# A change to a kernel

A Trainium2 kernel in raw Bass. Each change is traced through the code before it is run; then its result is given, and at the end why.

## The inputs

The reference program's inputs, by name, type and shape:

~~~text
x: float32 [4, 512, 128]
ctx_1024: float32 [4, 77, 128]
mask_BxS2_bf0: bool [4, 77]
L0_attn_Wq: float32 [128, 128]
L0_attn_bq: float32 [128]
L0_attn_Wk: float32 [128, 128]
L0_attn_bk: float32 [128]
L0_attn_Wv: float32 [128, 128]
L0_attn_bv: float32 [128]
L0_attn_Wo: float32 [128, 128]
L0_attn_bo: float32 [128]
L0_xattn_Q_W: float32 [128, 128]
L0_xattn_K_W: float32 [128, 128]
L0_xattn_V_W: float32 [128, 128]
L0_ffn_wqkv: float32 [2, 128, 1536]
L0_ffn_q_scale: float32 [2, 64]
L0_ffn_k_scale: float32 [2, 64]
L0_ffn_wo: float32 [2, 512, 128]
L0_ffn_ln_g: float32 [2, 128]
L0_ffn_ln_b: float32 [2, 128]
L0_ffn_w1: float32 [2, 128, 682]
L0_ffn_b1: float32 [2, 682]
L0_ffn_w2: float32 [2, 341, 128]
L0_ffn_b2: float32 [2, 128]
L1_attn_Wq: float32 [16, 8, 8]
L1_attn_Wk: float32 [16, 8, 8]
L1_attn_Wv: float32 [16, 8, 8]
L1_attn_W_O: float32 [128, 128]
L1_xattn_Wk: float32 [128, 128]
L1_xattn_Wv: float32 [128, 128]
L1_xattn_bv: float32 [128]
L1_xattn_Wq: float32 [128, 128]
L1_xattn_bq: float32 [128]
L1_xattn_Wo: float32 [128, 128]
L1_xattn_bo: float32 [128]
L1_ffn_gate_W: float32 [128, 8]
L1_ffn_gate_b: float32 [8]
L1_ffn_W1: float32 [8, 128, 256]
L1_ffn_b1: float32 [8, 256]
L1_ffn_W2: float32 [8, 256, 128]
L1_ffn_b2: float32 [8, 128]
L1_ffn_ln_gamma: float32 [128]
L1_ffn_ln_beta: float32 [128]
L2_attn_Wq: float32 [128, 128]
L2_attn_Wk: float32 [128, 128]
L2_attn_Wv: float32 [128, 128]
L2_attn_Wo: float32 [128, 128]
L2_attn_bo: float32 [128]
L2_attn_wk_comp: float32 [16]
L2_attn_wv_comp: float32 [16]
L2_attn_pe: float32 [16, 128]
L2_attn_Wg: float32 [128, 3]
L2_attn_bg: float32 [3]
L2_xattn_W: float32 [128, 128]
L2_xattn_b: float32 [128]
L2_xattn_D: float32 [1, 128]
L2_ffn_w_gate: float32 [128, 8]
L2_ffn_w_noise: float32 [128, 8]
L2_ffn_Wd: float32 [8, 128, 64]
L2_ffn_bd: float32 [8, 64]
L2_ffn_Wu: float32 [8, 64, 128]
L2_ffn_bu: float32 [8, 128]
L3_attn_ln_w: float32 [128]
L3_attn_ln_b: float32 [128]
L3_attn_in_proj_w: float32 [128, 512]
L3_attn_in_proj_b: float32 [512]
L3_attn_conv_w: float32 [256, 4]
L3_attn_conv_b: float32 [256]
L3_attn_x_proj_w: float32 [256, 96]
L3_attn_dt_proj_w: float32 [64, 256]
L3_attn_dt_proj_b: float32 [256]
L3_attn_A_log: float32 [256, 16]
L3_attn_D: float32 [256]
L3_attn_out_proj_w: float32 [256, 128]
L3_attn_out_proj_b: float32 [128]
L3_xattn_in_proj_weight: float32 [384, 128]
L3_xattn_in_proj_bias: float32 [384]
L3_xattn_out_proj_weight: float32 [128, 128]
L3_xattn_out_proj_bias: float32 [128]
L3_xattn_lambda_q1: float32 [4]
L3_xattn_lambda_k1: float32 [4]
L3_xattn_lambda_q2: float32 [4]
L3_xattn_lambda_k2: float32 [4]
L3_ffn_w_gate: float32 [512, 128]
L3_ffn_w_up: float32 [512, 128]
L3_ffn_w_down: float32 [128, 512]
~~~

## The kernel

This version passes the check below. Parts that the changes do not touch are left out, as marked.

~~~python
from collections import Counter
import numpy as np
import concourse.bass as bass
from concourse import mybir
F32 = mybir.dt.float32
BF16 = mybir.dt.bfloat16
U32 = mybir.dt.uint32
U8 = mybir.dt.uint8
ALU = mybir.AluOpType
ACT = mybir.ActivationFunctionType
AX = mybir.AxisListType
P = 128
B = 4
T = 512
D = 128
NT = T // P
S2 = 77
NEG = -1.0e30
FAR = -(2.0 ** 100)
# ... lines 20 to 40 left out
def rotary_tables():
    half = np.arange(0, F0_HD, 2, dtype=np.float32)
# ... lines 43 to 55 left out
def rope_tables():
# ... lines 57 to 60 left out
    pair = (f % A2_HD) // 2
    c, s = np.cos(a)[:, pair].T, np.sin(a)[:, pair].T
    return c, s * np.where(f % 2 == 0, -1.0, 1.0)[:, None]
def halfwords(a):
    bits = np.ascontiguousarray(a, np.float32).view(np.uint32) >> 16
    return np.ascontiguousarray(bits[:, 0::2] | (bits[:, 1::2] << 16)).view(np.float32)
def constants():
# ... lines 68 to 98 left out
    c["a2_seen"] = np.where(np.concatenate(seen, 1), 0.0, NEG)
    c["query_id"] = q[:, None] + 32 * np.arange(A2_J)[None, :]
    i, j = (p % 32)[:, None], np.arange(4)[None, :]
    c["submap"] = np.where(i < 16, i // 4 == j, i == 16 + j)
    c = {k: np.ascontiguousarray(v, np.float32) for k, v in c.items()}
    j, q = np.arange(F0_WIN)[None, :], (p % F0_WIN)[:, None]
    own, before = j <= q, j >= q
# ... lines 106 to 112 stand in the diff
def blockdiag(w):
    out = np.zeros((D, D), w.dtype)
    for h in range(w.shape[0]):
        out[8 * h:8 * h + 8, 8 * h:8 * h + 8] = w[h]
    return out
def term_places():
    out = np.zeros((4, 32, 2, 2, 3, P), np.float32)
    for pair in range(2):
# ... lines 121 to 152 left out
def segments(a):
    c = constants()
    seg = {}
# ... lines 156 to 164 left out
    seg["l0_xattn"] = [("x0_wq", a["L0_xattn_Q_W"].T), ("x0_wk", a["L0_xattn_K_W"].T), ("x0_wv", a["L0_xattn_V_W"].T)]
# ... lines 166 to 172 left out
               (f"f0_w1{l}", a["L0_ffn_w1"][l]),
               (f"f0_b1a{l}", column(a["L0_ffn_b1"][l][:F0_HID])), (f"f0_b1g{l}", column(a["L0_ffn_b1"][l][F0_HID:])),
               (f"f0_w2{l}", chunks(a["L0_ffn_w2"][l])), (f"f0_b2{l}", rows(a["L0_ffn_b2"][l]))]
# ... lines 176 to 182 stand in the diff
    seg["l1_xattn"] = [("x1_wq", a["L1_xattn_Wq"].T), ("x1_wk", a["L1_xattn_Wk"].T), ("x1_wv", a["L1_xattn_Wv"].T),
                       ("x1_wo", a["L1_xattn_Wo"].T), ("x1_bq", column(a["L1_xattn_bq"])),
                       ("x1_bv", rows(a["L1_xattn_bv"])), ("x1_bo", rows(a["L1_xattn_bo"]))]
    b2 = np.zeros((2, 2 * M1_E, D), np.float32)
    for i in range(2):
        b2[i, i * M1_E:(i + 1) * M1_E] = a["L1_ffn_b2"]
    seg["l1_ffn"] = [("m1_wg", a["L1_ffn_gate_W"]), ("m1_bg", rows(a["L1_ffn_gate_b"])),
# ... lines 190 to 194 left out
    seg["l2_attn"] = [(k, c[k]) for k in ("rope_c", "rope_s", "query_id", "fourfold", "quadmask", "a2_seen")] + [
# ... lines 196 to 226 left out
def pack(a):
    where, pieces, parts, at = {}, {}, [], 0
# ... lines 229 to 250 left out
    def link(self, ins):
        self.step(ins)
        self.wait()
class Lane:
    def __init__(self, net, index):
        nc = net.nc
        self.net, self.index = net, index
# ... lines 258 to 267 left out
        self.normed = [nc.alloc_semaphore(f"lane{index}_{k}") for k in ("statistics", "variance", "deviation", "normed", "turned", "features")]
        self.area = net.take(SCRATCH)
        self.tiles = {}
        self.pool = [nc.alloc_semaphore(f"lane{index}_signal{i}") for i in range(SIGNALS)]
        self.count = [0] * SIGNALS
        self.done = nc.alloc_semaphore(f"lane{index}_done")
        self.finished = 0
        self.steps = [nc.alloc_semaphore(f"lane{index}_{e}_step") for e in ("scalar", "pool", "vector")]
# ... lines 276 to 279 left out
    def bank(self, i, lo=0, hi=512):
        return self.psum[:, 512 * i + lo:512 * i + hi]
    def finish(self, ins):
        ins.then_inc(self.done, 1)
class Signals:
    def __init__(self, lane):
        self.lane, self.names, self.start = lane, {}, list(lane.count)
    def index(self, name):
        if name not in self.names:
            self.names[name] = len(self.names)
        return self.names[name]
    def up(self, name):
        i = self.index(name)
        self.lane.count[i] += 1
        return self.lane.pool[i], 1
    def at(self, name, n):
        i = self.index(name)
        return self.lane.pool[i], self.start[i] + n
# ... lines 298 to 305 left out
        self.lane, self.stage, self.at = lane, stage, 0
# ... lines 307 to 315 left out
class Net:
    def __init__(self, nc, where, pieces):
        self.nc, self.where, self.next = nc, where, SBUF_LOW
# ... lines 319 to 330 left out
        self.spot, at = {}, 0
# ... lines 332 to 337 left out
        self.early = nc.alloc_sbuf_tensor_at("early", [P, pieces["prepare"][1] - pieces["prepare"][0]], F32,
                                             offset=self.lanes[1].area)
# ... lines 340 to 342 left out
        at, self.next = self.next, self.next + -(-size // 32) * 32
        assert self.next <= SBUF_HIGH
        return at
    def sb(self, name, shape, dt=F32):
        at = self.take(int(np.prod(shape[1:])) * {F32: 4, BF16: 2, U8: 1}[dt])
        return self.nc.alloc_sbuf_tensor_at(name, shape, dt, offset=at)
    def w(self, key, lo=0, hi=None):
        seg, at, n, r = self.where[key]
        lo, hi = at + lo, at + (n if hi is None else hi)
        if seg == "base":
            return self.base[0:r, lo:hi]
        if seg == "prepare":
            return self.early[0:r, lo:hi]
        return self.ring[0:r, self.spot[seg][0] + lo:self.spot[seg][0] + hi]
    def w16(self, key):
        return self.w(key).bitcast(BF16)
    def entry(self, ln, name, seg):
        waits = []
        for k in ("base", "rows", seg, *(["contexts"] if seg not in ("l0_attn", "prepare") else [])):
            if k in self.loaded and (ln.index, name, k) not in self.met:
                self.met.add((ln.index, name, k))
                waits.append((self.loaded[k], 48 if k == "contexts" else 16))
        if ln.index == 0 and seg[:2] == "l3" and (name, "tables") not in self.met:
            self.met.add((name, "tables"))
            waits.append((self.lanes[1].done, 1))
        return waits
class Entry:
# ... lines 370 to 372 left out
    def early(self, eng):
# ... lines 374 to 382 left out
def tile(t, n=P):
    return slice(t * n, (t + 1) * n)
def bc(ap, n):
    return ap.unsqueeze(1).to_broadcast([ap.shape[0], n, ap.shape[1]])
def bci(ap, n):
    return ap.unsqueeze(2).to_broadcast([ap.shape[0], ap.shape[1], n])
def by_tile(ap):
    return ap.rearrange("p (t d) -> p t d", t=NT)
# ... lines 391 to 396 left out
        last = v.bn_aggr(ln.mv[:, t, :], ln.bn[:, t, :])
# ... lines 398 to 403 left out
def norm_apply(ln, s, v, src, dst, tag=""):
# ... lines 405 to 407 left out
    for t in range(NT):
        v.tensor_scalar(dst[:, t, :], src[:, t, :], ln.mv[:, t, 0:1], ln.rstd[:, t:t + 1],
                        ALU.subtract, ALU.mult).then_inc(*s.up(tag + "norm_ready"))
def norm_tensor(ln, s, pe, bank, src, tag=""):
# ... lines 412 to 414 left out
        last = pe.transpose(bank[:, tile(t)], src[:, t, :], ln.net.w("ident"))
    last.then_inc(*s.up(tag + "normT_in_psum"))
class Norm:
    def __init__(self, net, ln, k, j, row):
        self.ln, self.k, self.j, self.x, self.xn = ln, k, j, net.x[:, row, :, :], ln.rows[k % 2]
        self.now, self.to_come = [], []
        self.statistics, self.variance, self.deviation, self.normed, self.turned, self.features = ln.normed
    def wait(self, eng, n=NT):
# ... lines 423 to 429 left out
    def tensor(self, pe, bank, norms):
        for m in norms:
            if m.j is not None:
                for t in range(NT):
                    yield
                    m.wait(pe, t + 1)
                    last = pe.transpose(bank[:, tile(t)], m.xn[:, t, :], m.ln.net.w("ident"))
                last.then_inc(m.turned, 1)
    def scalar(self, act, bank, norms):
        for m in norms:
            if m.j is not None:
                yield
                act.wait_ge(m.turned, m.j + 1)
                act.activation(m.ln.xnT[:, :], bank, ACT.Copy).then_inc(m.features, 1)
# ... lines 444 to 453 left out
    def apply(self, v, norms):
        for m in norms:
            ln = m.ln
            yield
            v.wait_ge(m.variance, m.k + 1)
            v.wait_ge(m.deviation, m.k + 1)
            for t in range(NT):
                v.tensor_scalar(m.xn[:, t, :], m.x[:, t, :], ln.next_mv[:, t, 0:1], ln.next_rstd[:, t:t + 1],
                                ALU.subtract, ALU.mult).then_inc(m.normed, 1)
# ... lines 463 to 473 left out
def l0_attn(net, ln, row, s, sb, enter):
    w, ps, x = net.w, ln.bank, net.x[:, row, :, :]
    norm = ln.norm
    G = 4
# ... lines 478 to 493 left out
    mx = sb("mx", [P, G])
# ... lines 495 to 500 left out
    scale = A0_HD ** -0.5
    score_bank, turn_bank = (1, 2), (0, 3)
    def tensor(pe):
# ... lines 504 to 538 left out
        for g in range(G + 1):
            if g < G:
# ... lines 541 to 543 left out
                pe.matmul(ps(score_bank[g % 2]), qsel[:, tile(g)], kT[:, :], start=True, stop=True)\
                  .then_inc(*s.up("scores_in_psum"))
# ... lines 546 to 552 left out
                    last = pe.transpose(ps(turn_bank[j % 2])[:, tile(t)], a[:, j, tile(t)], w("ident"))
# ... lines 554 to 603 left out
        st = ln.vec_steps
# ... lines 605 to 661 left out
def cross_attn(net, ln, row, s, sb, enter, wq, wk, wv=None, bq=None, bv=None, wo=None, bo=None, scale=1.0, relu=False, kd=None,
               masked=False):
    w, ps, x = net.w, ln.bank, net.x[:, row, :, :]
    norm = ln.norm
# ... lines 666 to 671 left out
    mx = sb("mx", [P, NT])
# ... lines 673 to 685 left out
        pe.matmul(ps(1, 0, S2), w(wk), ctxT, start=True, stop=True).then_inc(*s.up("k_in_psum"))
# ... lines 687 to 704 left out
            last = pe.transpose(ps(2)[0:S2, tile(t)], a[:, t, :], w("ident"))
# ... lines 706 to 748 left out
    def vector(v):
        enter(v)
        st = ln.vec_steps
# ... lines 752 to 765 left out
        if masked:
            v.wait_ge(*s.at("scores_in_psum", 1))
# ... lines 768 to 770 left out
        else:
            v.wait_ge(*s.at("scores_in_psum", 1))
            st.link(v.tensor_reduce(mx[:, :], scores, AX.X, ALU.max))
        v.tensor_scalar(nmx[:, :], mx[:, :], -scale, None, ALU.mult).then_inc(*s.up("max_ready"))
# ... lines 775 to 787 left out
def f0_attn(net, ln, row, s, sb, enter, l):
    w, ps, x = net.w, ln.bank, net.x[:, row, :, :]
    norm = ln.norm
    y = norm.xn
    HB, W = F0_HB, T // F0_WIN
# ... lines 793 to 795 left out
    va = sb("va", [P, NT, F0_IN])
    vb = sb("vb", [P, NT, F0_IN])
    mx = sb("mx", [P, W, HB])
# ... lines 799 to 809 left out
    half = (slice(0, 64), slice(64, P))
# ... lines 811 to 817 left out
    def tensor(pe):
# ... lines 819 to 822 left out
                last = pe.transpose(ps(0)[:, tile(t)], y[:, t, :], w("ident"))
# ... lines 824 to 830 left out
        def values(t):
# ... lines 832 to 852 left out
        def scores(c):
# ... lines 854 to 859 left out
            bank = ps(c % 2).rearrange("p (b k) -> p b k", b=HB)
            pe.matmul(bank, net.w16("ident16"), bc(band[:, 1 + c % 2 if c else 0, :], HB), start=True, stop=False)
            for hb in range(HB):
                for e in range(2):
                    apart = T // 2 if c % 2 else T // 2 - F0_WIN
                    first = hb * T + F0_WIN * t
                    if c:
                        keys = kT[half[e], first:first + 2 * apart].rearrange("p (h k) -> p h k", h=2)[:, :, 0:F0_WIN]
                        to = bank[half[e], hb, :].rearrange("p (h k) -> p h k", h=2)
                    else:
                        keys, to = kT[half[e], first:first + F0_WIN], bank[half[e], hb, 0:F0_WIN]
                    last = pe.matmul(to, qT[half[e], hb, block(c)], keys, start=False, stop=(hb == HB - 1))
            last.then_inc(*s.up("scores_in_psum"))
        def turn(c):
            yield
            pe.wait_ge(*s.at("probs_ready", c + 1))
            if c >= 1:
                pe.wait_ge(*s.at("aT_ready", c))
            for hb in range(HB):
                last = pe.transpose(ps(2)[:, tile(hb)], a[:, c % 3, hb, :], w("ident"))
            last.then_inc(*s.up("aT_in_psum"))
        def apply(c):
            t = c // 2
            yield
            pe.wait_ge(*s.at("aT_ready", c + 1))
            if c == 0:
                pe.wait_ge(*s.landed("vb_ready", 2))
            if c % 2 == 0 and t >= 1:
                pe.wait_ge(*s.at("oT_ready", t))
            for hb in range(HB):
                for e in range(2):
                    f = slice((2 * hb + e) * F0_HD, (2 * hb + e + 1) * F0_HD)
                    last = pe.matmul(ps(3)[half[e], P * hb + 64 * (c % 2):P * hb + 64 * (c % 2) + 64], (va if c % 2 else vb)[:, t, f],
                                     aT[:, c % 2, hb, half[e]], start=True, stop=True)
            last.then_inc(*s.up("blocks_done"))
# ... lines 895 to 908 left out
    def scalar(act):
# ... lines 910 to 925 left out
        def inverse(k):
            yield
            act.wait_ge(*s.at("log_ready", HB * (k + 1)))
            act.activation(rn[:, HB * k:HB * (k + 1), :], rn[:, HB * k:HB * (k + 1), :], ACT.Exp, scale=-0.5).then_inc(*s.up("rn_ready"))
# ... lines 930 to 941 left out
        for t in range(NT):
            yield
            act.wait_ge(*s.at("va_in_psum", t + 1))
            act.activation(va[:, t, :], ps(t % 2), ACT.Copy).then_inc(*s.up("va_ready"))
        for i in range(W + 3):
# ... lines 947 to 959 left out
            if i < W:
                act.wait_ge(*s.at("shifted", i + 1))
                act.activation(a[:, i % 3, :, :], a[:, i % 3, :, :], ACT.Exp, scale=8.0).then_inc(*s.up("exp_ready"))
# ... lines 963 to 976 left out
    def vector(v_):
        enter(v_)
        st = ln.vec_steps
# ... lines 980 to 982 left out
        def scale(n):
# ... lines 984 to 1006 left out
        for i in range(W + 1):
# ... lines 1008 to 1013 left out
            if i < W:
                bank = ps(i % 2).rearrange("p (b k) -> p b k", b=HB)
                yield
                v_.wait_ge(*s.at("scores_in_psum", i + 1))
# ... lines 1018 to 1021 left out
                v_.tensor_tensor(a[:, i % 3, :, :], bank, bci(mx[:, i, :], P), ALU.subtract).then_inc(*s.up("shifted"))
# ... lines 1023 to 1025 left out
    def sync(sp):
# ... lines 1027 to 1037 left out
        sp.dma_start(vb[0:64, :, :], va[0:64, :, :]).then_inc(*s.lands("vb_ready"))
        sp.dma_start(vb[64:P, 1:NT, :], va[64:P, 0:NT - 1, :]).then_inc(*s.lands("vb_ready"))
    return tensor, scalar, gpsimd, vector, sync
def f0_mlp(net, ln, row, s, sb, enter, l):
    w, ps, x = net.w, ln.bank, net.x[:, row, :, :]
    norm = ln.norm
# ... lines 1044 to 1056 left out
        yield from norm_tensor(ln, s, pe, ps(1), src=hn)
# ... lines 1058 to 1080 left out
    def scalar(act):
        enter(act)
        act.activation(h[:, :, 0:64], y[:, :, 0:64], ACT.Copy).then_inc(*s.up("shifted_ready"))
        yield
        act.wait_ge(*s.at("shift_in_psum", 1))
        act.activation(h[:, :, 64:D], ps(0, 0, NT * 64).rearrange("p (t d) -> p t d", t=NT), ACT.Copy)\
           .then_inc(*s.up("shifted_ready"))
        yield
        act.wait_ge(*s.at("normT_in_psum", 1))
        act.activation(hT[:, :], ps(1), ACT.Identity, bias=w(f"f0_b{l}"), scale=w(f"f0_g{l}")).then_inc(*s.up("hT_ready"))
        for c, (_, n) in enumerate(F0_CH):
            yield
            act.wait_ge(*s.at("gate_in_psum", c + 1))
            act.activation(gate[0:n, c, :], ps(gate_bank[c])[0:n, :], ACT.Gelu, bias=w(f"f0_b1g{l}", c, c + 1)[0:n, :])\
               .then_inc(*s.up("gate_ready"))
        yield from norm.scalar(act, ps(1), norm.to_come)
# ... lines 1097 to 1100 left out
    def vector(v):
        enter(v)
        st = ln.vec_steps
# ... lines 1104 to 1118 left out
        if l < F0_L - 1:
            ln.finish(v.tensor_tensor(y[:, :, :], y[:, :, :], by_tile(ps(0)), ALU.add))
        else:
            st.link(v.tensor_tensor(y[:, :, :], y[:, :, :], by_tile(ps(0)), ALU.add))
            ln.finish(v.tensor_tensor(x, x, y[:, :, :], ALU.add))
    return tensor, scalar, gpsimd, vector
def l1_attn(net, ln, row, s, sb, enter):
# ... lines 1126 to 1132 stand in the diff
    part = {"q": sb("q_parts", [P, 3, T], BF16), "k": sb("k_parts", [P, 3, T], BF16)}
    rest = sb("rest", [P, 2, T])
# ... lines 1135 to 1149 stand in the diff
        enter.early(pe)
        norm.wait_features(pe)
        pe.matmul(ps(1), w("a1_wq"), ln.xnT[:, :], start=True, stop=True).then_inc(*s.up("qk_in_psum"))
# ... lines 1153 to 1161 left out
        for n in range(4):
# ... lines 1163 to 1166 left out
            for i in range(3):
                for j in range(SETS):
                    last = pe.matmul(ps(j), places[group[j], n // 2, n % 2, i, :], part["qk"[n % 2]][group[j], i, :],
                                     start=(i == 0), stop=(i == 2))
            last.then_inc(*s.up("placed_in_psum"))
# ... lines 1172 to 1229 stand in the diff
            last = pe.matmul(ps(0)[:, tile(t)], cat[:, 32 * t:32 * t + 32, :].rearrange("p e c -> p (e c)"),
                             w("a1_wo"), start=True, stop=True)
        last.then_inc(*s.up("y_in_psum"))
    def scalar(act):
        enter(act)
        for i, name in enumerate("qk"):
            yield
            act.wait_ge(*s.at("qk_in_psum", i + 1))
            act.activation(part[name][:, 0, :], ps(1 + i), ACT.Copy).then_inc(*s.up("first_parts"))
        yield
        act.wait_ge(*s.at("v_in_psum", 1))
        act.wait_ge(*s.at("va_filled", 1))
        act.activation(va[:, :, :, 0:A1_HD], ps(3).rearrange("p (t h d) -> p t h d", t=NT, h=A1_H), ACT.Copy)\
           .then_inc(*s.up("va_ready"))
        for i, name in enumerate("qk"):
            yield
            act.wait_ge(*s.at("rest_ready", i + 1))
            act.activation(part[name][:, 1, :], rest[:, i, :], ACT.Copy).then_inc(*s.up("second_parts"))
        for n in range(4):
            yield
# ... lines 1250 to 1278 stand in the diff
            g.tensor_tensor(part[name][:, 2, :], rest[:, i, :], part[name][:, 1, :], ALU.subtract).then_inc(*s.up("third_parts"))
        yield from norm.gpsimd(g)
    def vector(v):
        enter(v)
        st = ln.vec_steps
        for i, name in enumerate("qk"):
            yield
            v.wait_ge(*s.at("first_parts", i + 1))
            v.scalar_tensor_tensor(out=rest[:, i, :], in0=part[name][:, 0, :], scalar=-1.0, in1=ps(1 + i), op0=ALU.mult, op1=ALU.add)\
             .then_inc(*s.up("rest_ready"))
        for n in range(4):
            yield
            v.wait_ge(*s.at("placed_in_psum", n + 1))
            to = ops[:, SETS + n // 2:2 * SETS:2, n % 2, :]
            if n % 2:
                ins = v.tensor_scalar(to, banks(2, 2), w("a1_lift", n // 2, n // 2 + 1), None, ALU.add)
            else:
                ins = v.tensor_copy(to, banks(2, 2))
            ins.then_inc(*s.up("high_placed"))
# ... lines 1298 to 1332 stand in the diff
        ln.finish(v.tensor_tensor(x, x, by_tile(ps(0)), ALU.add))
    return tensor, scalar, gpsimd, vector
def top2(net, v, st, values, sel, top, topi, topf):
    for t in range(NT):
        st.step(v.max(top[:, t, :], values[:, t, :]))
    st.wait()
    for t in range(NT):
        st.step(v.max_index(topi[:, t, :], top[:, t, :], values[:, t, :]))
# ... lines 1341 to 1343 left out
        last = v.tensor_tensor(sel[:, :, i, :], net.w("iota8").rearrange("p (t e) -> p t e", t=NT), bci(topf[:, :, i], 8), ALU.is_equal)
        st.step(last)
    st.wait()
def l1_ffn(net, ln, row, s, sb, enter):
    w, ps, x = net.w, ln.bank, net.x[:, row, :, :]
    norm = ln.norm
# ... lines 1350 to 1353 left out
    mx = sb("mx", [P, NT])
# ... lines 1355 to 1383 left out
                    last = pe.transpose(ps(3)[:, tile(t)], boost[:, t, :], w("ident"))
# ... lines 1385 to 1401 left out
                        last = pe.transpose(ps(3)[0:2 * E, tile(t)], sel[:, t, :, :].rearrange("p i e -> p (i e)"), w("ident"))
# ... lines 1403 to 1424 left out
    def scalar(act):
        enter(act)
        for i in range(2):
# ... lines 1428 to 1431 left out
            for e in range(E + 1):
# ... lines 1433 to 1442 left out
                if n == 1 and i == 0:
                    act.wait_ge(*s.at("logits_shifted", 1))
                    act.activation(gate[:, :, :], lg[:, :, :], ACT.Exp).then_inc(*s.up("gate_exp"))
# ... lines 1446 to 1453 left out
        yield from norm_pool(ln, s, g, tag="out_")
    def vector(v):
        enter(v)
        st = ln.vec_steps
        def logits():
# ... lines 1459 to 1462 left out
            v.tensor_tensor(lg[:, :, :], lg[:, :, :], bci(mx[:, :], E), ALU.subtract).then_inc(*s.up("logits_shifted"))
# ... lines 1464 to 1484 left out
        def add_bias(i):
# ... lines 1486 to 1488 left out
            v.tensor_tensor(eo[:, i, :, :], eo[:, i, :, :], by_tile(ps(3)), ALU.add).then_inc(*s.up("bias_added"))
# ... lines 1490 to 1511 left out
        yield from norm_stats(ln, s, v, res, tag="out_")
        yield from norm_apply(ln, s, v, res, boost, tag="out_")
# ... lines 1514 to 1520 left out
def l2_attn(net, ln, row, s, sb, enter):
    w, ps, x = net.w, ln.bank, net.x[:, row, :, :]
    norm = ln.norm
    J, C, GR = A2_J, A2_C, 4
    NG = J // GR
    scale = A2_HD ** -0.5
# ... lines 1527 to 1553 left out
    mx = sb("mx", [P, GR * 4, 3])
# ... lines 1555 to 1561 left out
    def tensor(pe):
# ... lines 1563 to 1581 left out
            last = pe.transpose(ps(3)[:, tile(t)], kp[:, 32 + t * P:32 + (t + 1) * P], w("ident"))
# ... lines 1583 to 1629 left out
        def scores(j):
# ... lines 1631 to 1636 left out
            last.then_inc(*s.up("scores_in_psum"))
        def turn(j):
            yield
            pe.wait_ge(*s.at("probs_ready", j // GR + 1))
            if j >= 1:
                pe.wait_ge(*s.at("pT_ready", j))
            for g in range(4):
                last = pe.transpose(ps(2)[0:C, tile(g)], sc[:, (j // GR) % 2, j % GR, g, :], w("ident"))
            last.then_inc(*s.up("pT_in_psum"))
        def values(j):
# ... lines 1647 to 1669 left out
    def scalar(act):
# ... lines 1671 to 1674 left out
        act.activation(vtok, by_tile(ps(3)), ACT.Copy).then_inc(*s.up("vtok_ready"))
        yield
        act.wait_ge(*s.at("ktok_in_psum", 1))
        act.activation(ktok, by_tile(ps(3)), ACT.Copy).then_inc(*s.up("ktok_ready"))
# ... lines 1679 to 1681 left out
        act.activation(kall[:, :, 64:64 + A2_NB], bc(ps(0, 0, A2_NB), J), ACT.Copy).then_inc(*s.up("comp_ready"))
# ... lines 1683 to 1693 left out
        act.activation(kall[:, :, 64 + A2_NB:C], bc(ps(0, 0, A2_M), J), ACT.Copy).then_inc(*s.up("keys_ready"))
# ... lines 1695 to 1699 left out
        act.activation(gl[:, :, :], gl[:, :, :], ACT.Exp).then_inc(*s.up("gates_exp"))
# ... lines 1701 to 1705 left out
        for i in range(J + 5):
# ... lines 1707 to 1713 left out
            if i % GR == GR - 1 and i < J:
# ... lines 1715 to 1717 left out
                act.activation(sc[:, g % 2, :, :, :], sc[:, g % 2, :, :, :], ACT.Exp, scale=scale).then_inc(*s.up("exp_ready"))
        yield from norm.scalar(act, ps(1), norm.to_come)
    def gpsimd(g_):
        enter(g_)
        g_.memset(kp[:, 0:32], 0.0).then_inc(*s.up("pad_ready"))
        def spread(j):
            yield
            if j >= 2:
                g_.wait_ge(*s.at("scores_in_psum", j - 1))
# ... lines 1727 to 1744 left out
        st = ln.vec_steps
# ... lines 1746 to 1767 left out
        st.link(v.scalar_tensor_tensor(out=pos[:, :].rearrange("p (k m) -> p k m", k=A2_TOP), in0=bci(topf[:, 0:A2_TOP], A2_SB),
                                       scalar=float(A2_CB), in1=bc(w("iota", 0, A2_SB), A2_TOP), op0=ALU.mult, op1=ALU.add))
# ... lines 1770 to 1861 left out
    w, ps, x = net.w, ln.bank, net.x[:, row, :, :]
    norm = ln.norm
# ... lines 1864 to 1899 left out
            last = pe.transpose(ps(2)[0:E, tile(t)], gate[:, t, :], w("ident"))
# ... lines 1901 to 1914 left out
    def scalar(act):
        enter(act)
        for c in range(C):
            yield
            act.wait_ge(*s.at("hidden_in_psum", c + 1))
            act.activation(h[:, c, :], ps(hidden_bank[c]), ACT.Relu, bias=w("m2_bd", c, c + 1)).then_inc(*s.up("hidden_ready"))
        yield from norm.scalar(act, ps(0), norm.to_come)
        yield
        act.wait_ge(*s.at("top_shifted", 1))
        act.activation(g2[:, :, :], g2[:, :, :], ACT.Exp).then_inc(*s.up("top_exp"))
        yield
        act.wait_ge(*s.at("gateT_in_psum", 1))
        act.activation(gateT[:, :], ps(2)[0:E, :], ACT.Copy).then_inc(*s.up("gateT_ready"))
# ... lines 1928 to 1932 left out
        st = ln.vec_steps
# ... lines 1934 to 1945 left out
        st.link(v.scalar_tensor_tensor(out=g2[:, :, :], in0=g2[:, :, :], scalar=0.5, in1=bci(rden[:, :], 2), op0=ALU.mult, op1=ALU.mult))
# ... lines 1947 to 1958 left out
def l3_attn(net, ln, row, s, sb, enter):
    w, ps, x = net.w, ln.bank, net.x[:, row, :, :]
    norm = ln.norm
    C, NS, R = A3_C, A3_N, A3_R
# ... lines 1963 to 1987 left out
        yield from norm_tensor(ln, s, pe, ps(0), src=hn, tag="inner_")
# ... lines 1989 to 2026 left out
                    pe.matmul(ps(2 + c), w("ident"), hc[:, c, :], start=(n == 1), stop=(n == NS)).then_inc(*s.up("state_added"))
# ... lines 2028 to 2040 left out
        st = ln.act_steps
        yield
        act.wait_ge(*s.at("inner_normT_in_psum", 1))
        act.activation(hT, ps(0), ACT.Identity, bias=w("a3_b"), scale=w("a3_g")).then_inc(*s.up("hT_ready"))
# ... lines 2045 to 2091 left out
        yield from norm_pool(ln, s, g, tag="inner_")
# ... lines 2093 to 2109 left out
        st = ln.vec_steps
        yield
        norm.wait(v)
        yield from norm_stats(ln, s, v, norm.xn, tag="inner_")
        yield from norm_apply(ln, s, v, norm.xn, hn, tag="inner_")
# ... lines 2115 to 2124 left out
        st.link(v.scalar_tensor_tensor(out=bc3, in0=part[:, :], scalar=w("a3_parts", 0, 1)[0:96, :], in1=bc3, op0=ALU.mult, op1=ALU.add))
# ... lines 2126 to 2173 left out
def l3_xattn(net, ln, row, s, sb, enter):
    w, ps, x = net.w, ln.bank, net.x[:, row, :, :]
    norm = ln.norm
    ctxT = net.ctxT[:, row, :]
    H, R, TOP = X3_H, 4, 16
    STEPS, FILLS = 4 * NT, H // 2
    scale = X3_SD ** -0.5
    ops = sb("operands", [P, 2, T])
# ... lines 2182 to 2184 left out
    va = sb("va", [S2, 2, H, 32])
    mp = sb("mp", [P, NT, 2, R, 32])
    ex = sb("ex", [S2, 4, 2, T])
    oS = sb("oS", [P, 2, T])
# ... lines 2189 to 2192 left out
    group = [slice(32 * r, 32 * r + 32) for r in range(R)]
    def banks(first, n):
        return ln.psum[:, 512 * first:512 * (first + n)].rearrange("p (e k) -> p e k", e=n)
# ... lines 2196 to 2198 left out
    def tensor(pe):
# ... lines 2200 to 2227 left out
                last = pe.transpose(ps(i)[:, tile(t)], mp[:, t, i, :, :].rearrange("p r c -> p (r c)"), w("ident"))
            last.then_inc(*s.up("maxima_in_psum"))
        def keyed(g):
            i, e, a, _ = fill(g // 2)
            yield
            if g == 0:
                pe.wait_ge(*s.at("maxima_ready", 2))
            else:
                pe.wait_ge(*s.at("exp_done", g))
            for b in range(2):
                last = pe.matmul(ps(b)[0:S2, :], km[group[2 * e + b], i, 2 * a + g % 2, :], ops[group[2 * e + b], i, :], start=True, stop=True)
            last.then_inc(*s.up("keyed_in_psum"))
        def apply(n):
            h = fill(n)[3]
            yield
            pe.wait_ge(*s.at("exp_done", 2 * n + 2))
            if n >= 1:
                pe.wait_ge(*s.at("oS_ready", n))
            for b in range(2):
                for half in range(2):
                    last = pe.matmul(ps(3)[group[2 * b + half], :], va[:, half, h + 2 * b, :], ex[:, (2 * n + half) % 4, b, :],
                                     start=True, stop=True)
            last.then_inc(*s.up("applied"))
        def heads(n):
            yield
            pe.wait_ge(*s.at("oS_ready", n + 1))
            if n >= 1:
                pe.wait_ge(*s.at("cat_ready", n))
            for t in range(NT):
                last = pe.transpose(ps(2)[:, tile(t)], oS[:, n % 2, tile(t)], w("ident"))
            last.then_inc(*s.up("heads_in_psum"))
# ... lines 2259 to 2271 left out
            last = pe.transpose(ps(1)[:, tile(t)], cat[:, t, :, :].rearrange("p h d -> p (h d)"), w("ident"))
# ... lines 2273 to 2293 left out
            act.activation(oS[:, n % 2, :], ps(3), ACT.Copy).then_inc(*s.up("oS_ready"))
# ... lines 2295 to 2320 left out
    def vector(v):
        enter(v)
        st = ln.vec_steps
# ... lines 2324 to 2328 left out
        values = vt[:, :].rearrange("p (h d) -> p h d", h=H)
# ... lines 2330 to 2343 left out
            v.tensor_tensor(ops[:, i, :], ops[:, i, :], ps(i), ALU.add).then_inc(*s.up("maxima_ready"))
# ... lines 2345 to 2353 left out
            v.tensor_tensor(cat[:, :, h:h + 3:2, :], parts[:, :, 0:R:2, :], parts[:, :, 1:R:2, :], ALU.add).then_inc(*s.up("cat_ready"))
# ... lines 2355 to 2360 left out
def l3_ffn(net, ln, row, s, sb, enter):
    w, ps, x = net.w, ln.bank, net.x[:, row, :, :]
    norm = ln.norm
# ... lines 2364 to 2367 left out
    mx = sb("mx", [P, NT])
# ... lines 2369 to 2381 left out
    ident16 = net.w16("ident16")
# ... lines 2383 to 2413 left out
    def scalar(act):
        enter(act)
        yield
        act.wait_ge(*s.at("xqT_in_psum", 1))
        act.activation(xqT[:, :], ps(2).bitcast(BF16)[:, 0:T], ACT.Copy).then_inc(*s.up("xqT_ready"))
        yield
        act.wait_ge(*s.at("factors_ready", 1))
        for t in range(NT + 1):
            yield
            if t < NT:
                act.wait_ge(*s.at("gate_in_psum", t + 1))
                if t >= 2:
                    act.wait_ge(*s.at("products_ready", t - 1))
                act.activation(g[:, t % 2, :], ps(0), ACT.Silu, scale=fg[:, t:t + 1]).then_inc(*s.up("gate_ready"))
            yield
            if t >= 1:
                act.wait_ge(*s.at("pT_in_psum", t))
                if t >= 3:
                    act.wait_ge(*s.at("y_in_psum", t - 2))
                act.activation(pT[:, (t - 1) % 2, :], ps(2).bitcast(BF16)[:, 0:F3_IN], ACT.Copy).then_inc(*s.up("pT_ready"))
# ... lines 2434 to 2438 left out
        st = ln.vec_steps
# ... lines 2440 to 2484 left out
    w, ps = net.w, ln.bank
    norm = ln.norm
# ... lines 2487 to 2494 left out
    def tensor(pe):
        enter(pe)
        yield from norm.tensor(pe, ps(1), norm.to_come)
        yield
        pe.wait_ge(*s.at("absum_ready", 1))
        pe.matmul(ps(0, 0, 3), w("ones"), absum[:, :], start=True, stop=True).then_inc(*s.up("total_in_psum"))
    def scalar(act):
        enter(act)
        act.activation(net.a3[:, :, :], w("a3_alog").rearrange("p (c n) -> p c n", c=A3_C), ACT.Exp).then_inc(*s.up("a3_exp"))
        yield
        act.wait_ge(*s.at("a3_exp", 1))
        act.activation(net.a3[:, :, :], net.a3[:, :, :], ACT.Copy, scale=-1.0).then_inc(*s.up("a3_ready"))
        yield
        act.wait_ge(*s.at("lambda_sums", 1))
        act.activation(lexp[:, :], lsum[:, :], ACT.Exp).then_inc(*s.up("lambda_exp"))
        yield from norm.scalar(act, ps(1), norm.to_come)
# ... lines 2511 to 2516 left out
        st = ln.vec_steps
# ... lines 2518 to 2538 left out
def stage_list():
    f0 = [("l0_ffn", f, dict(l=l)) for l in range(F0_L) for f in (f0_attn, f0_mlp)]
    return [
# ... lines 2542 to 2545 left out
        [("l1_xattn", cross_attn, dict(wq="x1_wq", wk="x1_wk", wv="x1_wv", bq="x1_bq", bv="x1_bv", wo="x1_wo", bo="x1_bo",
                                       scale=D ** -0.5))],
# ... lines 2548 to 2580 left out
        earlier = [j for j in names[:i] if net.spot[j][0] < hi and lo < net.spot[j][1]]
# ... lines 2582 to 2590 left out
    last = sorted((max(n for n, u in enumerate(units) if u[3] == row), i, row)
                  for i, units in enumerate(plans) for row in range(i, B, 2))
# ... lines 2593 to 2603 left out
    def then_inc(self, sem, n):
        self.log.append(("signal", sem, n, self.delay))
# ... lines 2606 to 2611 left out
    def wait_ge(self, sem, n):
        self.log.append(("wait", sem, n))
    def sem_inc(self, sem, n):
        self.work(0.05).then_inc(sem, n)
    def matmul(self, out, lhsT, rhs, start, stop):
        rows = lhsT.shape[0]
        share = 0.3 if rows <= 32 else 0.6 if rows <= 64 else 1.0
        return self.work(0.05 + share * width(out) * (0.0006 if rhs.dtype == BF16 else 0.0018))
    def transpose(self, out, in_, identity):
        return self.work(0.06 + 0.0009 * width(out))
    def activation(self, out, in_, func, bias=0.0, scale=1.0, accum_out=None):
        return self.work(0.18 + 0.00084 * width(out) + (0.2 if accum_out is not None else 0.0))
    def tensor_tensor(self, out, in0, in1, op):
        return self.work(0.16 + 0.00104 * width(out))
    def tensor_scalar(self, out, in0, scalar1, scalar2, op0, op1=None):
        return self.work(0.18 + 0.00104 * width(out))
    def scalar_tensor_tensor(self, out, in0, scalar, in1, op0, op1):
        return self.work(0.2 + 0.0011 * width(out))
# ... lines 2630 to 2633 left out
    def tensor_reduce(self, out, in_, axis, op, apply_absolute_value=False):
        return self.work(0.16 + 0.00104 * width(in_))
# ... lines 2636 to 2639 left out
    def memset(self, out, value):
        return self.work(0.16 + 0.0006 * width(out))
# ... lines 2642 to 2654 left out
    def tensor_tensor(self, out, in0, in1, op):
        return self.work(0.25 + 0.002 * width(out))
    def tensor_scalar(self, out, in0, scalar1, scalar2, op0, op1=None):
        return self.work(0.25 + 0.002 * width(out))
# ... lines 2659 to 2732 left out
def run_lanes(net, plans, packed, pieces):
# ... lines 2734 to 2740 left out
    first = Meter()
# ... lines 2742 to 2770 left out
def kernel(**inputs):
# ... lines 2772 to 2774 left out
    packed, where, pieces = pack(a)
# ... lines 2776 to 2788 left out
~~~

## The check

Each version is built for the chip and then run in the instruction-level simulator with its race detector on. The run must end, and the outputs must be finite and agree with the reference within bounds. A version can fail by a data race, a semaphore race, a deadlock, NaN or inf, wrong values, a read of memory that it has not written, or a refusal by the build. The simulator fills memory that was never written with NaN and refuses most reads of bytes that still belong to an earlier tile.

## Change 1, to the kernel above

~~~diff
--- before.py
+++ after.py
@@ -106,7 +106,7 @@
     c["band16"] = halfwords(np.where(np.concatenate([own, before & False, own, before, before, own], 1), 0.0, FAR))
     c["ident16"] = halfwords(np.eye(P))
     c["later16"] = halfwords(np.where(p[None, :] <= p[:, None], 0.0, FAR))
-    c["laterT16"] = halfwords(np.where(p[None, :] >= p[:, None], 0.0, FAR))
+    c["laterT"] = np.ascontiguousarray(np.where(p[None, :] >= p[:, None], 3.0e38, 0.0), np.float32)
     c["places16"] = halfwords(term_places())
     c["part16"] = halfwords((p[:, None] % 32 == np.arange(32)[None, :]) & (p[:, None] < 96))
     return c
@@ -176,7 +176,7 @@
     seg["l0_ffn"] = f0
     row = np.arange(P)
     lift = np.stack([(row % 64 - 32 * (1 - pair)) // 2 == 12 for pair in range(2)], 1).astype(np.float32)
-    seg["l1_attn"] = [(k, c[k]) for k in ("later16", "laterT16", "places16")] + [
+    seg["l1_attn"] = [(k, c[k]) for k in ("later16", "laterT", "places16")] + [
         ("a1_lift", lift),
         ("a1_wq", blockdiag(a["L1_attn_Wq"])), ("a1_wk", blockdiag(a["L1_attn_Wk"])),
         ("a1_wv", blockdiag(a["L1_attn_Wv"])), ("a1_wo", a["L1_attn_W_O"])]
@@ -1126,7 +1126,6 @@
     w, ps, x = net.w, ln.bank, net.x[:, row, :, :]
     norm = ln.norm
     SETS, R = A1_H // 4, 4
-    PAIRS = 2 * NT
     ORDER = list(range(NT))[::-1]
     LIFT = 24
     scale = A1_HD ** -0.5
@@ -1135,15 +1134,37 @@
     ops = sb("operands", [P, 2 * SETS, 2, T], BF16)
     va = sb("va", [P, NT, A1_H, 32])
     mx = sb("mx", [P, SETS, NT, R])
-    mp = sb("mp", [P, NT, R, 32], BF16)
-    ex = sb("ex", [P, 2, R, T])
-    oS = sb("oS", [P, T])
+    mp = sb("mp", [P, SETS, NT, R, 32], BF16)
+    STEPS, SLOTS = 10, 8
+    ex = sb("ex", [P, SLOTS, T])
+    oS = rest
     rden = sb("rden", [P, SETS, NT, R])
     cat = sb("cat", [P, D, NT])
     group = [slice(32 * r, 32 * r + 32) for r in range(R)]
     half = [slice(64 * e, 64 * e + 64) for e in range(2)]
     late = (1, 3, 0, 2)
     places = net.w16("places16").rearrange("p (h m i r) -> p h m i r", h=2, m=2, i=3)
+    users = []
+    for j in range(SETS):
+        users += [(j, i) for i in range(4)] + ([("heads", j - 1)] if j else []) + [(j, i) for i in range(4, STEPS)]
+    users.append(("heads", SETS - 1))
+    def turn(user):
+        return ps(users.index(user) % 3)
+    def wait_turn(pe, user):
+        n = users.index(user) - 3
+        if n == -1:
+            pe.wait_ge(*s.at("maxima_ready", SETS))
+        elif n >= 0:
+            j, i = users[n]
+            if j == "heads":
+                pe.wait_ge(*s.at("cat_ready", i + 1))
+            else:
+                pe.wait_ge(*s.at("exp_done", STEPS * j + i + 1))
+    def slot(j, i):
+        return (STEPS * j + i) % SLOTS
+    def maxima(j):
+        at = T * (j % 2)
+        return ps(3 - j // 2).bitcast(BF16)[:, at:at + T]
     def banks(first, n):
         return ln.psum[:, 512 * first:512 * (first + n)].rearrange("p (e k) -> p e k", e=n)
     def tensor(pe):
@@ -1172,58 +1193,77 @@
         def heads(j):
             yield
             pe.wait_ge(*s.at("oS_ready", j + 1))
+            wait_turn(pe, ("heads", j))
             for t in range(NT):
-                last = pe.transpose(ps(2)[:, tile(t)], oS[:, tile(t)], w("ident"))
+                last = pe.transpose(turn(("heads", j))[:, tile(t)], oS[:, j % 2, tile(t)], w("ident"))
             last.then_inc(*s.up("heads_in_psum"))
-        def apply(j, kt):
-            yield
-            pe.wait_ge(*s.at("exp_done", PAIRS * j + 2 * kt + 2))
-            for r in range(R):
-                last = pe.matmul(ps(3)[group[r], P * kt:T], va[:, kt, R * j + r, :], ex[:, kt % 2, r, 0:T - P * kt],
-                                 start=(kt == 0), stop=(kt == NT - 1))
+        def product(j, r, kt, values):
+            return pe.matmul(ps(3)[group[r], P * kt:T], va[:, kt, R * j + r, :], values, start=(kt == 0), stop=(kt == 2))
+        def apply(j, k):
+            yield
+            pe.wait_ge(*s.at("later_only", 8 * j + (2, 6, 8)[k]))
+            if k == 0:
+                if j >= 1:
+                    pe.wait_ge(*s.at("oS_ready", j))
+                for r in range(R):
+                    last = product(j, r, 0, ex[:, slot(j, r), :])
+            elif k == 1:
+                for r in range(R):
+                    product(j, r, 1, ex[:, slot(j, 4 + r), 0:3 * P])
+                for r in range(R):
+                    last = product(j, r, 3, ex[:, slot(j, 4 + r), 3 * P:T])
+            else:
+                for r in range(R):
+                    at = 2 * P * (r // 2)
+                    last = product(j, r, 2, ex[:, slot(j, 8 + r % 2), at:at + 2 * P])
             last.then_inc(*s.up("applied"))
+        def keyed(j, i):
+            yield
+            wait_turn(pe, (j, i))
+            pe.wait_ge(*s.at("maxima_ready", j + 1))
+            at = 0
+            for r, kt in [(i, 0)] if i < 4 else [(i - 4, 1), (i - 4, 3)] if i < 8 else [(i - 8, 2), (i - 6, 2)]:
+                e, p, n = r % 2, 2 * j + r // 2, T - P * kt
+                last = pe.matmul(turn((j, i))[:, at:at + n], ops[half[e], p, 1, tile(kt)], ops[half[e], p, 0, P * kt:T], start=True, stop=True)
+                at += n
+            last.then_inc(*s.up("keyed_in_psum"))
         yield
         pe.wait_ge(*s.at("low_placed", 4))
         pe.wait_ge(*s.at("high_placed", 4))
+        for n in range(2 * NT * SETS):
+            j, g, b = n // (2 * NT), n // 2 % NT, n % 2
+            t, to = ORDER[g], P * (ORDER[g] + 1)
+            yield
+            if n >= 2:
+                pe.wait_ge(*s.at("row_max", n - 1))
+            for bank in (2 * b, 2 * b + 1):
+                r = late.index(bank)
+                early, p = group[bank ^ 1], 2 * j + r // 2
+                pe.matmul(ps(bank, 0, to), ops[early, p, 0, tile(t)], ops[early, p, 1, 0:to], start=True, stop=False)
+            for bank in (2 * b, 2 * b + 1):
+                last = pe.matmul(ps(bank, to - P, to), net.w16("ident16"), net.w16("later16"), start=False, stop=True)
+            last.then_inc(*s.up("scores_in_psum"))
+        yield
+        pe.wait_ge(*s.at("mp_ready", 1))
         for j in range(SETS):
-            if j >= 1:
-                yield from heads(j - 1)
-                yield
-                pe.wait_ge(*s.at("cat_ready", j))
-            for g in range(NT):
-                t, n = ORDER[g], P * (ORDER[g] + 1)
-                yield
-                if g >= 1:
-                    pe.wait_ge(*s.at("row_max", NT * j + g))
-                for r in range(R):
-                    early, p = group[late[r] ^ 1], 2 * j + r // 2
-                    pe.matmul(ps(late[r], 0, n), ops[early, p, 0, tile(t)], ops[early, p, 1, 0:n], start=True, stop=False)
-                for r in range(R):
-                    last = pe.matmul(ps(r, n - P, n), net.w16("ident16"), net.w16("later16"), start=False, stop=True)
-                last.then_inc(*s.up("scores_in_psum"))
-            yield
-            pe.wait_ge(*s.at("mp_ready", j + 1))
             for t in range(NT):
-                last = pe.transpose(ps(0).bitcast(BF16)[:, tile(t)], mp[:, t, :, :].rearrange("p r c -> p (r c)"), net.w16("ident16"))
+                last = pe.transpose(maxima(j)[:, tile(t)], mp[:, j, t, :, :].rearrange("p r c -> p (r c)"), net.w16("ident16"))
             last.then_inc(*s.up("maxima_in_psum"))
-            yield
-            pe.wait_ge(*s.at("maxima_ready", j + 1))
-            for g in range(PAIRS):
-                kt, p = g // 2, 2 * j + g % 2
-                n = T - P * kt
-                yield
-                if g >= 1:
-                    pe.wait_ge(*s.at("exp_done", PAIRS * j + g))
-                for e in range(2):
-                    pe.matmul(ps(e, 0, n), ops[half[e], p, 1, tile(kt)], ops[half[e], p, 0, P * kt:T], start=True, stop=False)
-                for e in range(2):
-                    last = pe.matmul(ps(e, 0, P), net.w16("ident16"), net.w16("laterT16"), start=False, stop=True)
-                last.then_inc(*s.up("keyed_in_psum"))
-                if g % 2 == 0 and kt >= 1:
-                    yield from apply(j, kt - 1)
-            yield from apply(j, NT - 1)
+        for j in range(SETS):
+            for i in range(STEPS):
+                if j >= 1 and i == 0:
+                    yield from apply(j - 1, 1)
+                if j >= 1 and i == 2:
+                    yield from apply(j - 1, 2)
+                if j >= 1 and i == 4:
+                    yield from heads(j - 1)
+                if i == 6:
+                    yield from apply(j, 0)
+                yield from keyed(j, i)
+        yield from apply(SETS - 1, 1)
+        yield from apply(SETS - 1, 2)
+        yield from norm.tensor(pe, ps(2), norm.to_come)
         yield from heads(SETS - 1)
-        yield from norm.tensor(pe, ps(1), norm.to_come)
         yield
         pe.wait_ge(*s.at("cat_ready", SETS))
         for t in range(NT):
@@ -1250,29 +1290,31 @@
             act.wait_ge(*s.at("placed_in_psum", n + 1))
             act.activation(ops[:, n // 2:SETS:2, n % 2, :], banks(0, 2), ACT.Identity,
                            bias=w("a1_lift", n // 2, n // 2 + 1) if n % 2 else 0.0).then_inc(*s.up("low_placed"))
+        def output(j):
+            yield
+            act.wait_ge(*s.at("applied", 3 * (j + 1)))
+            if j >= 2:
+                act.wait_ge(*s.at("heads_in_psum", j - 1))
+            act.activation(oS[:, j % 2, :], ps(3), ACT.Copy).then_inc(*s.up("oS_ready"))
         for j in range(SETS):
-            for g in range(PAIRS):
-                kt = g // 2
+            for i in range(STEPS):
+                if j >= 1 and i == 2:
+                    yield from output(j - 1)
                 yield
-                act.wait_ge(*s.at("keyed_in_psum", PAIRS * j + g + 1))
-                if kt >= 2 and g % 2 == 0:
-                    act.wait_ge(*s.at("applied", NT * j + kt - 1))
-                h = 2 * (g % 2)
-                act.activation(ex[:, kt % 2, h:h + 2, 0:T - P * kt], banks(0, 2)[:, :, 0:T - P * kt], ACT.Exp, scale=scale)\
-                   .then_inc(*s.up("exp_done"))
-            yield
-            act.wait_ge(*s.at("applied", NT * (j + 1)))
-            if j >= 1:
-                act.wait_ge(*s.at("heads_in_psum", j))
-            act.activation(oS[:, :], ps(3), ACT.Copy).then_inc(*s.up("oS_ready"))
-        yield from norm.scalar(act, ps(1), norm.to_come)
+                act.wait_ge(*s.at("keyed_in_psum", STEPS * j + i + 1))
+                if STEPS * j + i >= SLOTS:
+                    was, kind = divmod(STEPS * j + i - SLOTS, STEPS)
+                    act.wait_ge(*s.at("applied", 3 * was + kind // 4 + 1))
+                act.activation(ex[:, slot(j, i), :], turn((j, i)), ACT.Exp, scale=scale).then_inc(*s.up("exp_done"))
+        yield from output(SETS - 1)
+        yield from norm.scalar(act, ps(2), norm.to_come)
     def gpsimd(g):
         enter(g)
         g.memset(va[:, :, :, A1_HD + 1:32], 0.0).then_inc(*s.up("va_zeroed"))
         g.memset(va[:, :, :, A1_HD:A1_HD + 1], 1.0).then_inc(*s.up("va_zeroed"))
         yield
         g.wait_ge(*s.at("va_zeroed", 2))
-        g.memset(mp[:, :, :, :], 0.0).then_inc(*s.up("va_filled"))
+        g.memset(mp[:, :, :, :, :], 0.0).then_inc(*s.up("va_filled"))
         for i, name in enumerate("qk"):
             yield
             g.wait_ge(*s.at("second_parts", i + 1))
@@ -1298,35 +1340,44 @@
         def finish(j):
             yield
             v.wait_ge(*s.at("heads_in_psum", j + 1))
-            heads = ps(2).rearrange("p (t r f) -> p t r f", t=NT, r=R)
+            heads = turn(("heads", j)).rearrange("p (t r f) -> p t r f", t=NT, r=R)
             st.link(v.reciprocal(rden[:, j, :, :], heads[:, :, :, A1_HD]))
             for t in range(NT):
                 last = v.tensor_tensor(cat[:, 32 * j:32 * j + 32, t].rearrange("p (r d) -> p r d", r=R),
                                        heads[:, t, :, 0:A1_HD], bci(rden[:, j, t, :], A1_HD), ALU.mult)
             last.then_inc(*s.up("cat_ready"))
+        def keep_later(j, i):
+            yield
+            v.wait_ge(*s.at("exp_done", STEPS * j + i + 1))
+            if i < 4:
+                first = ex[:, slot(j, i - 1):slot(j, i) + 1, 0:P]
+            else:
+                first = by_tile(ex[:, slot(j, i), :])[:, 0:NT:3 if i < 8 else 2, :]
+            v.tensor_tensor(first, first, bc(w("laterT"), 2), ALU.min).then_inc(*s.up("later_only"))
+        for n in range(2 * NT * SETS):
+            j, g, b = n // (2 * NT), n // 2 % NT, n % 2
+            t, to = ORDER[g], P * (ORDER[g] + 1)
+            yield
+            v.wait_ge(*s.at("scores_in_psum", n + 1))
+            v.tensor_reduce(mx[:, j, t, 2 * b:2 * b + 2], banks(2 * b, 2)[:, :, 0:to], AX.X, ALU.max).then_inc(*s.up("row_max"))
         yield
         v.wait_ge(*s.at("va_filled", 1))
+        v.wait_ge(*s.at("row_max", 2 * NT * SETS))
+        st.link(v.tensor_scalar(mp[:, :, :, :, LIFT], mx[:, :, :, :], -1.0, None, ALU.mult))
+        v.scalar_tensor_tensor(out=mp[:, :, :, :, LIFT + 1], in0=mx[:, :, :, :], scalar=-1.0, in1=mp[:, :, :, :, LIFT],
+                               op0=ALU.mult, op1=ALU.subtract).then_inc(*s.up("mp_ready"))
         for j in range(SETS):
-            if j >= 1:
-                yield from finish(j - 1)
+            yield
+            v.wait_ge(*s.at("maxima_in_psum", j + 1))
+            pair = ops[:, 2 * j:2 * j + 2, 0, :]
+            v.tensor_tensor(pair, pair, bc(maxima(j), 2), ALU.add).then_inc(*s.up("maxima_ready"))
+        for j in range(SETS):
             if j == 2:
                 yield from norm.vector(v)
-            for g in range(NT):
-                t, n = ORDER[g], P * (ORDER[g] + 1)
-                yield
-                v.wait_ge(*s.at("scores_in_psum", NT * j + g + 1))
-                v.tensor_reduce(mx[:, j, t, :], banks(0, R)[:, :, 0:n], AX.X, ALU.max).then_inc(*s.up("row_max"))
-            yield
-            v.wait_ge(*s.at("row_max", NT * (j + 1)))
-            if j >= 1:
-                v.wait_ge(*s.at("maxima_ready", j))
-            st.link(v.tensor_scalar(mp[:, :, :, LIFT], mx[:, j, :, :], -1.0, None, ALU.mult))
-            v.scalar_tensor_tensor(out=mp[:, :, :, LIFT + 1], in0=mx[:, j, :, :], scalar=-1.0, in1=mp[:, :, :, LIFT],
-                                   op0=ALU.mult, op1=ALU.subtract).then_inc(*s.up("mp_ready"))
-            yield
-            v.wait_ge(*s.at("maxima_in_psum", j + 1))
-            pair = ops[:, 2 * j:2 * j + 2, 0, :]
-            v.tensor_tensor(pair, pair, bc(ps(0).bitcast(BF16)[:, 0:T], 2), ALU.add).then_inc(*s.up("maxima_ready"))
+            for i in (1, 3, 4, 5, 6, 7, 8, 9):
+                if j >= 1 and i == 4:
+                    yield from finish(j - 1)
+                yield from keep_later(j, i)
         yield from finish(SETS - 1)
         yield
         v.wait_ge(*s.at("y_in_psum", 1))
~~~

### Trace

1. Hunks in order.
- `constants`: `laterT16` (bf16, 0 or FAR) becomes `laterT` (fp32, 3e38 where column >= partition, else 0); the segment list follows.
- Buffers: `mp` gains a SETS axis; `ex` is [P, 8, T]; `oS = rest` [P, 2, T]. New `users`, `turn` (banks 0-2), `wait_turn`, `slot`, `maxima` (bf16 halves of banks 3, 2).
- PE: all score passes first (bank pairs), then all maxima, then `keyed`, `apply`, `heads` interleaved; `norm.tensor` moves to bank 2, before the last `heads`.
- ACT: Exp per `keyed`, `output` into `oS[:, j % 2]`, `norm.scalar` on bank 2.
- Pool: memset of the larger `mp`.
- DVE: `row_max` per bank pair, one `mp_ready`, `keep_later` signalling `later_only`.

2. Sizes. `blockdiag` uses 8-wide heads, so A1_H = 16, SETS = 4. `users` has 10 + 11·3 + 1 = 44 entries. Index of (j, i): (0, i) = i; (1,0..3) = 10..13, heads 0 = 14, (1,4..9) = 15..20; heads 1 = 25; heads 2 = 36; (3,4..9) = 37..42; heads 3 = 43. `ex` stays 16 KiB; `mp` grows 1 to 4 KiB; `oS` frees 2 KiB. Growth is small. One new signal name, `later_only`; SIGNALS is left out.

3. Score loop. n = 0 writes banks 0, 1, n = 1 banks 2, 3, after `low_placed` 4 and `high_placed` 4. n = 2 waits `row_max` 1, the read of banks 0, 1; n = 31 waits 30, the read of n = 29. Two matmuls of a step start at partitions `group[bank ^ 1]` but target different banks. Bank 0: `late.index(0)` = 2, p = 2j+1, early = group[1], matching the old r = 2 trip. `mx` column equals the bank, as in the old reduce over `banks(0, R)`.

4. Maxima. DVE waits `row_max` 32 and `va_filled` 1 before writing `mp`; PE waits `mp_ready` 1, so all reduces are complete. `maxima(0)`, `maxima(1)` are the bf16 columns 0:512 and 512:1024 of bank 3; 2 and 3 are in bank 2. DVE reads `maxima(0)` after `maxima_in_psum` 1. PE goes straight on to j = 1 with no wait: `for j in range(SETS): for t ...: pe.transpose(maxima(j)...)`. Does the j = 1 write to bank 3 overlap the DVE read of bank 3? Nothing orders them. The bytes are disjoint (0:1024 against 1024:2048 per partition), but bank and quadrants are the same. The Trainium skill, "PSUM — Partial Sum Buffer", states that two engines on one bank and quadrant collide even on disjoint columns, and that guards must go by bank. The same holds for j = 2 (read after count 3) against the j = 3 write in bank 2. This is an unordered same-bank pair, by construction of the printed lines.

5. First `keyed` trips. (0,0): n = -3, bank 0, waits `maxima_ready` 1; last reader was `row_max`, covered through `mp_ready`. (0,1) bank 1 likewise. (0,2): n = -1, waits `maxima_ready` 4, freeing bank 2; this also covers `apply(0, 0)` into bank 3, issued later. (0,3) waits `exp_done` 1. (1,6): index 17, n = 14 is heads 0, waits `cat_ready` 1. Closed.

6. Row tiles in `keyed`. i = 4..7: both matmuls share r. i = 8: r = 0 and 2, e = 0 for both; i = 9: r = 1 and 3, e = 1. One row tile per bank in each `keyed` step. Widths 384+128 and 256+256 fill all 512 columns, so Exp reads only written data. The second `start=True` clears bits only.

7. `ex` slots. Step m uses slot m % 8. m = 8 waits `applied` 1 (apply(0,0) reads steps 0-3); m = 12: divmod(4,10) = (0,4), `applied` 2; m = 16: kind 8, `applied` 3. `keep_later` slices `slot(j, i-1):slot(j, i)+1`; 10j+i-1 is even for i = 1, 3, so no wrap. `later_only` counts: i = 1, 3 give 2; 4..7 give 6; 8, 9 give 8, matching (2, 6, 8). Blocks 0, 3 and 0, 2 are the diagonal tiles. Masked entries: min(exp, 0) = 0; an unmasked future score above the row maximum could overflow Exp to inf on the way, which depends on data; small head width makes it unlikely.

8. Deadlock test. PE at (1,0): apply(0,1) needs `later_only` 6, so exp 8; available. keyed(1,0) needs exp 8. At i = 2: apply(0,2) needs exp 10, which needs `applied` 1. ACT at (1,2) runs output(0), needing `applied` 3, issued before keyed(1,2). heads(0) needs `oS_ready` 1 and `exp_done` 12. DVE finish(0) sits after keep_later(1,3), needing exp 14, from keyed(1,3), issued before heads(0). apply(1,0) needs `later_only` 10, `oS_ready` 1. No cycle appears.

9. Accumulation in bank 3. kt = 0 starts each quadrant with all 512 columns; kt 1, 3, 2 add; stop on kt = 2, the last. apply(j,0) waits `oS_ready` j. `rest` readers (ACT, Pool third parts) finish before the `placed` matmuls, whose waits are left out; `output` comes far later through `applied`. `oS[:, j%2]` reuse waits `heads_in_psum` j-1.

10. Norm on bank 2. Last users: index 41 = (3,8), 41 % 3 = 2. `norm.tensor` follows apply(3,2), which waited `later_only` 32, implying exp 40, past exp 39. heads 3 uses 43 % 3 = 1, waits `exp_done` for index 40 = (3,7), 38. ACT order output(3), then `norm.scalar`; PE norm needs only DVE `normed`, given at j == 2. Final `ps(0)`: last read by exp 40, covered. Could the moved norm overwrite `ln.xnT`? Its readers are the early projections, long complete.

11. Removed waits: `cat_ready` j before scores, `maxima_ready` j before `mp` rewrite. Both are replaced, by `wait_turn` and by the per-set `mp`. DVE write of `ops` pair after PE score reads is ordered by `row_max` 32.

12. Weighing. All byte-level accesses traced are ordered, and counts agree. The open fault is step 4: the DVE read of `maxima(0)` in bank 3 against the PE transposes into `maxima(1)`, then the same in bank 2. No semaphore separates them on any schedule, and the check counts a PSUM bank conflict as a race. It comes before any possible Exp overflow. The remaining doubt is whether the detector tracks banks or only bytes; with bytes only the version would pass. The forecast is a bank conflict.

Verdict before the run: it fails with a data race (chance of passing: 38 in 100).

### Result

The version failed with a data race.

~~~text
PsumBankConflict: PSUM bank conflict (core 0): DVE READ(lane0_banks) and the earlier PE WRITE(lane0_banks) both use PSUM bank 3, partitions 0-31, and nothing orders them: the earlier instruction is PE instruction #2553 and engine DVE is only synchronized with PE instructions through #2549.
Prior Instruction I-7931 :  PE Matmult out=[dt.bfloat16@lane0_banks_set+3968:[[4096, 128], [1, 128]]] in=[dt.bfloat16@base_53_set+2728:[[2856, 128], [1, 128]], dt.bfloat16@l1_attn_lane0_mp_140_set+896:[[2048, 128], [1, 128]]] start_tensor_calc=True stop_tensor_calc=True is_transpose=True tile_size=(128, 128) tile_position=(0, 0)  update:S[lane0_signal11]++1
Current Instruction I-7943 : DVE TensorTensor wait:S[lane0_signal11]>=41 out=[dt.bfloat16@l1_attn_lane0_operands_137_set:[[8192, 128], [1024, 2], [1, 512]]] in=[dt.bfloat16@l1_attn_lane0_operands_137_set:[[8192, 128], [1024, 2], [1, 512]], dt.bfloat16@lane0_banks_set+3072:[[4096, 128], [0, 2], [1, 512]]] op=AluOpType.add  update:S[lane0_signal12]++1
~~~

## Trying a fix

Step 4 found it: PE #2553 is the last j = 1 transpose (offset 3968), DVE's `maxima(0)` read starts at 3072, both in bank 3, and DVE is synchronized only through #2549. Each read must await both sets of its bank; the changed wait also mends bank 2.

~~~diff
--- before.py
+++ after.py
@@ -1369,5 +1369,5 @@
         for j in range(SETS):
             yield
-            v.wait_ge(*s.at("maxima_in_psum", j + 1))
+            v.wait_ge(*s.at("maxima_in_psum", 2 * (j // 2) + 2))
             pair = ops[:, 2 * j:2 * j + 2, 0, :]
             v.tensor_tensor(pair, pair, bc(maxima(j), 2), ALU.add).then_inc(*s.up("maxima_ready"))
~~~

DVE now waits for counts 2, 2, 4, 4, so both sets of a bank are written before either is read. PE issues all four sets without waiting for `maxima_ready`, so no cycle arises. Bank 2 is reused only after `maxima_ready` 4, and bank 3 later still in PE order. The counts stay even per bank and no space is added. A fault hidden behind this one, such as Exp overflow, remains the risk. Chance of passing: 85 in 100.

The patched version passed the check.

The run reported no bank conflict and no other checked fault; it was not made on a chip. The patch cures the fault: DVE's add for set 0 can no longer start before set 1's transposes finish, nor set 2's before set 3's. "Each read must await both sets of its bank" is too strong: a PE wait for `maxima_ready` 1 before set 1 and 3 before set 3 would also do by the printed waits, though it was not run. The bank 2 half was not tested alone.

## Why change 1 failed

The rule comes from the Trainium skill, "PSUM — Partial Sum Buffer": two engines must be kept apart per bank and quadrant, even on disjoint columns. A chip is harmed when the accesses overlap: a collision error, and colliding reads mostly return wrong data. The original kernel used bank 0 for one set at a time, with `maxima_ready` waited before the `keyed` matmuls reused it.

The trace in hindsight. Step 4 decided it, and its account of the missing order holds. The failing run settles the doubt of step 12: the detector tracks banks, not only bytes. The twin conflict in bank 2 (sets 2 and 3) was not run to a report; the patched version orders it by the same wait. The Exp overflow of step 7 was a guess about data; the patched version leaves that arithmetic alone, and its outputs were finite. An inf there could arise only in a masked entry, and `keep_later` takes its minimum with 0 before `apply` reads it. Step 2 left SIGNALS open as unseen, step 9 rested on left-out waits before the `placed` matmuls, and step 10 on `norm.wait` and `norm.vector`, whose bodies are not printed.

To carry over. When a change packs two results into one PSUM bank, check whether one engine may read or write the second while another still reads or writes the first; disjoint columns do not protect, so it takes a wait, a separate bank or a separate quadrant.
